# A change to a kernel

A Trainium2 kernel in raw Bass. Each change is traced through the code before it is run; then its result is given, and at the end why.

## The inputs

The reference program's inputs, by name, type and shape:

~~~text
x: float32 [8, 512, 256]
ctx_1024: float32 [8, 1601, 256]
g_xattn: float32 [2]
g_ffn: float32 [2]
L0_xattn_Wv: float32 [256, 256]
L0_xattn_Wk: float32 [256, 256]
L0_xattn_Wq: float32 [256, 256]
L0_xattn_Wo: float32 [256, 256]
L0_xattn_bo: float32 [256]
L0_ffn_Wr: float32 [256, 4]
L0_ffn_br: float32 [4]
L0_ffn_We1: float32 [4, 256, 1024]
L0_ffn_be1: float32 [4, 1024]
L0_ffn_We2: float32 [4, 1024, 256]
L0_ffn_be2: float32 [4, 256]
L1_xattn_Q_weight: float32 [256, 256]
L1_xattn_K_weight: float32 [256, 256]
L1_xattn_V_weight: float32 [256, 256]
L1_xattn_Q_A: float32 [16, 256]
L1_xattn_Q_B: float32 [256, 16]
L1_xattn_K_A: float32 [16, 256]
L1_xattn_K_B: float32 [256, 16]
L1_xattn_V_A: float32 [16, 256]
L1_xattn_V_B: float32 [256, 16]
L1_xattn_O_weight: float32 [256, 256]
L1_ffn_gamma: float32 [256]
L1_ffn_beta: float32 [256]
L1_ffn_w_q: float32 [2048, 256]
L1_ffn_keys: float32 [8, 64, 2, 128]
L1_ffn_key_in: float32 [4096, 256]
L1_ffn_key_out: float32 [4096, 256]
~~~

## The kernel

This version passes the check below. Parts that the changes do not touch are left out, as marked.

~~~python
from contextlib import ExitStack
import concourse.bass as bass
from concourse import mybir
F32 = mybir.dt.float32
BF16 = mybir.dt.bfloat16
U32 = mybir.dt.uint32
I32 = mybir.dt.int32
ALU = mybir.AluOpType
ACT = mybir.ActivationFunctionType
AX = mybir.AxisListType
P = 128
B, S, D = 8, 512, 256
KEYS = 1601
# ... lines 14 to 16 left out
KT = -(-KEYS // P)
H, DH = 16, 16
HG = 4
G = H // HG
LN_EPS = 1e-5
def key_rows(kt):
    return min(P, KEYS - kt * P)
# ... lines 24 to 26 left out
class Own:
    def __init__(self, eng, sem, i=0, per=0):
        self.eng, self.sem, self.base, self.n = eng, sem, i * per, 0
    def then(self, ins):
        self.n += 1
        ins.then_inc(self.sem, 1)
        self.eng.wait_ge(self.sem, self.base + self.n)
def gate(eng, sem):
    eng.sem_inc(sem, 1)
# ... lines 36 to 46 left out
def norm_tiles(nc, dve, own, x, out, stats, mv, ve, rstd, gates, var_ready, sd_ready, sd, done):
    gate(dve, gates)
    for q in range(QT):
        ins = nc.vector.bn_stats(stats[:, q, :], x(q))
    own.then(ins)
    gate(dve, gates)
    for q in range(QT):
        ins = nc.vector.bn_aggr(mv[:, q, :], stats[:, q, :])
    own.then(ins)
    nc.vector.tensor_scalar(ve[:, :], mv[:, :, 1], LN_EPS, None, ALU.add).then_inc(var_ready, 1)
    dve.wait_ge(*sd_ready)
    own.then(nc.vector.reciprocal(rstd[:, :], sd[:, :]))
    for q in range(QT):
        nc.vector.tensor_scalar(out(q), x(q), mv[:, q, 0:1], rstd[:, q:q + 1],
                                ALU.subtract, ALU.mult).then_inc(done, 1)
def project(nc, sem, t):
# ... lines 63 to 66 left out
    with Stage(nc, "pj") as st:
# ... lines 68 to 72 left out
        v = st.sb("v", [P, PB, G, KT, HG * DH])
# ... lines 74 to 78 left out
        own, normed, var, sdr = sem("pj_dve_own"), sem("pj_normed"), sem("pj_var"), sem("pj_sd")
# ... lines 80 to 86 left out
        with nc.Block() as block:
            @block.sync
            def _(sp):
# ... lines 90 to 95 left out
                def step(i, s, load):
                    b = i * PB + s
                    sp.wait_ge(third, (b + 1) * NCH)
                    sp.wait_ge(v_out, (b + 1) * KT + 2)
                    for part in range(3):
                        sp.dma_start(t["k_dram"][b, part].rearrange("(m p) n -> p m n", p=P),
                                     parts["k"][:, s, part, :, :]).then_inc(stored[s], 16)
                        sp.dma_start(t["q_dram"][b, part].rearrange("(m p) n -> p m n", p=P),
                                     parts["q"][:, s, part, :, :]).then_inc(stored[s], 16)
                    sp.dma_start(t["v_dram"][b].rearrange("g p n -> p g n"),
                                 v[:, s, :, :, :].rearrange("p g k c -> p g (k c)")).then_inc(stored[s], 16)
                    if load:
                        sp.wait_ge(ctx_used, b + 1)
                        sp.dma_start(ctx[:, s, :, :], t["ctxT_in"][b + PB]).then_inc(ctx_in[s], 16)
                with sp.Fori(0, B // PB - 1) as i:
                    for s in range(PB):
                        step(i, s, True)
                for s in range(PB):
                    step(B // PB - 1, s, False)
# ... lines 115 to 117 left out
            def _(pe):
                pe.wait_ge(weights, 48)
                pe.wait_ge(t["consts"], t["consts_n"])
                with pe.Fori(0, B // PB) as i:
                    for s in range(PB):
# ... lines 123 to 130 left out
                        for kt in range(KT):
                            r = key_rows(kt)
                            pe.wait_ge(v_out, b * KT + kt + 1)
                            for k in range(KC):
                                ins = nc.tensor.matmul(ps_v[0:r, (KT * s + kt) % 2, 0:D], ctx[:, s, k, kt * P:kt * P + r],
                                                       w["wv"][:, k, :], start=k == 0, stop=k == KC - 1)
                            ins.then_inc(v_mm, 1)
                        pe.wait_ge(v_mm, (b + 1) * KT)
# ... lines 139 to 154 left out
            def _(act):
                act.sem_inc(v_out, 2)
                act.wait_ge(v_clear, 1)
                with act.Fori(0, B // PB) as i:
                    for s in range(PB):
                        b = i * PB + s
                        def part1(c):
                            what, m, a, n = chunks[c]
                            act.wait_ge(mm, b * NCH + c + 1)
                            nc.scalar.activation(out_of(what, s, 0, m, a, n), ps_c[:, (NCH * s + c) % RING, 0:n],
                                                 ACT.Copy).then_inc(first, 1)
                        def part2(c):
                            what, m, a, n = chunks[c]
                            act.wait_ge(left, b * NCH + c + 1 + RING)
                            nc.scalar.activation(out_of(what, s, 1, m, a, n), rest[:, (NCH * s + c) % RING, 0:n],
                                                 ACT.Copy).then_inc(second, 1)
# ... lines 171 to 178 left out
                        for kt in range(KT):
                            r = key_rows(kt)
                            act.wait_ge(v_mm, b * KT + kt + 1)
                            nc.scalar.activation(v[0:r, s, :, kt, :],
                                                 ps_v[0:r, (KT * s + kt) % 2, 0:D].rearrange("p (g c) -> p g c", g=G),
                                                 ACT.Copy).then_inc(v_out, 1)
# ... lines 185 to 190 left out
            def _(dve):
                nc.vector.memset(v[:, :, :, KT - 1, :], 0.0).then_inc(v_clear, 1)
# ... lines 193 to 195 left out
                with dve.Fori(0, B // PB) as i:
                    for s in range(PB):
                        b = i * PB + s
                        me = Own(dve, own, b, 3)
# ... lines 200 to 208 left out
                                                    out_of(what, s, 1, m, a, n), ALU.subtract).then_inc(third, 1)
                        norm_tiles(nc, dve, me, lambda q: t["x_tile"](b * QT + q), lambda q: xn[:, s, q, :],
                                   stats, mv, ve, rstd, t["dve_gate"], var, (sdr, b + 1), sd, normed)
                        for c in range(NKC):
                            subtract1(c)
                            if c:
                                subtract2(c - 1)
                        subtract2(NKC - 1)
                        dve.wait_ge(turned, b + 1)
                        nc.vector.tensor_copy(xnT[:, s, :, :], ps_t[:, :, :]).then_inc(xnT_ready, 1)
                        for c in range(NKC, NCH):
                            subtract1(c)
                            if c > NKC:
                                subtract2(c - 1)
                        subtract2(NCH - 1)
Q_PART = [0, 1, 0, 2, 0, 1]
K_PART = [0, 0, 1, 0, 2, 1]
TERMS = DH * len(Q_PART)
STACK = TERMS + 3
def attend_heads(nc, sem, t):
    SLOTS = G
    PRING, SBANKS, MBANKS = 8, 3, 2
    NST = KT * HG
    max_jobs = [(j, q, h) for j in range(HG) for q in range(QT) for h in range(2)]
    HALF = 1024
# ... lines 234 to 239 stand in the diff
        vw = st.sb("vw", [P, 2, KT * HG, 2 * DH])
        pr = st.sb("pr", [P, PRING, S])
        pmax, nmax = st.sb("pmax", [P, HG * QT, 2]), st.sb("nmax", [P, HG * QT])
        mrest, mpart = st.sb("mrest", [HG * QT, 2, P]), st.sb("mpart", [HG * QT, 3, P], BF16)
        acc, den, o = st.sb("acc", [P, S]), st.sb("den", [P, 2, S]), st.sb("o", [P, S])
        ps_s, ps_m, ps_o = st.ps("pss", [P, SBANKS, 512]), st.ps("psm", [P, MBANKS, HALF]), st.ps("pso", [P, 512])
        kq_in, v_in = [sem(f"at_kq{s}") for s in range(SLOTS)], [sem(f"at_v{s}") for s in range(2)]
        kq_used, v_used, v_wide = sem("at_kq_used"), sem("at_v_used"), sem("at_v_wide")
# ... lines 248 to 255 stand in the diff
                def load(b, g):
                    u, v_slot = b * G + g, g % 2
                    sp.wait_ge(kq_used, u + 1)
                    for n, (kp, qp) in enumerate(zip(K_PART, Q_PART)):
                        rows = slice(g * HG * DH, (g + 1) * HG * DH)
                        sp.dma_start(ks[n * DH:(n + 1) * DH, g, :, :],
                                     t["k_dram"][b, kp, rows].rearrange("(j d) n -> d j n", d=DH)).then_inc(kq_in[g], 16)
                        sp.dma_start(qs[n * DH:(n + 1) * DH, g, :, :],
                                     t["q_dram"][b, qp, rows].rearrange("(j d) n -> d j n", d=DH)).then_inc(kq_in[g], 16)
                    sp.wait_ge(v_dense_used, u + 1)
                    sp.dma_start(vd[:, v_slot, :, :].rearrange("p a c -> p (a c)"), t["v_dram"][b, g]).then_inc(v_in[v_slot], 16)
                def rows_out(b, g):
                    u = b * G + g
                    sp.wait_ge(m_parts, u + 2)
                    for part in range(3):
                        sp.dma_start(qs[TERMS + part:TERMS + part + 1, g, :, :].rearrange("p j (q n) -> p (j q) n", n=P),
                                     mpart[:, part, :]).then_inc(m_in, 16)
                def heads_out(b, g):
                    sp.wait_ge(o_ready, b * G + g + 2)
# ... lines 275 to 302 stand in the diff
                        pe.wait_ge(kq_in[g], b * 16 * (NLOAD - 1) + 16 * (NLOAD - 1))
                        pe.wait_ge(m_parts, u + 1)
                    pe.wait_ge(m_red, u * len(max_jobs) + n + 1)
                    for a, w in spans(HALF if h == 0 else KEYS - HALF, 512):
                        ins = nc.tensor.matmul(ps_m[:, h, a:a + w], qs[0:TERMS, g, j, q * P:q * P + P],
                                               ks[0:TERMS, g, j, h * HALF + a:h * HALF + a + w], start=True, stop=True)
                    ins.then_inc(m_mm, 1)
                def turn_max(u):
                    pe.wait_ge(m_all, u + 1)
                    nc.tensor.transpose(ps_m[0:HG * QT, 0, 0:P], nmax[:, :], t["ident"][:, :]).then_inc(m_turned, 1)
                def scores(u, g, n):
                    kt, j = n // HG, n % HG
                    r = key_rows(kt)
                    pe.wait_ge(expd, u * NST + n + 1 + (SBANKS - 1 if g == n == 0 else 0))
                    nc.tensor.matmul(ps_s[0:r, (NST * g + n) % SBANKS, :], ks[:, g, j, kt * P:kt * P + r], qs[:, g, j, :],
                                     start=True, stop=True).then_inc(s_mm, 1)
                def values(u, g, n):
                    kt, j = n // HG, n % HG
                    r = key_rows(kt)
                    pe.wait_ge(expd, u * NST + n + 1 + SBANKS)
                    nc.tensor.matmul(ps_o[j * 32:(j + 1) * 32, :], vw[0:r, g % 2, kt * HG + j, :],
# ... lines 324 to 341 stand in the diff
                            pe.wait_ge(acc_out, u + 1)
                        if kt:
                            for j in range(HG):
                                values(u, g, (kt - 1) * HG + j)
                    pe.wait_ge(pv, (u + 1) * NST + PRING)
                    pe.sem_inc(kq_used, 1)
                    pe.sem_inc(v_used, 1)
                for n in range(len(max_jobs)):
                    max_product(0, 0, 0, n)
                turn_max(0)
                with pe.Fori(0, B - 1) as b:
                    for g in range(G):
                        unit(b, g, (b, g + 1) if g + 1 < G else (b + 1, 0))
                for g in range(G):
                    unit(B - 1, g, (B - 1, g + 1) if g + 1 < G else None)
# ... lines 357 to 376 stand in the diff
                        dve.wait_ge(m_mm, u * len(max_jobs) + n + 1)
                        nc.vector.tensor_reduce(pmax[:, j * QT + q, h:h + 1], ps_m[:, h, 0:w], AX.X, ALU.max).then_inc(m_red, 1)
                    dve.wait_ge(m_red, (u + 1) * len(max_jobs) + MBANKS)
                    nc.vector.tensor_reduce(nmax[:, :], pmax[:, :, :], AX.X, ALU.max, negate=True).then_inc(m_all, 1)
                    dve.wait_ge(m_turned, u + 1)
                    dve.wait_ge(m_in, u * 48 + 1)
                    me.then(nc.vector.tensor_copy(mpart[:, 0, :], ps_m[0:HG * QT, 0, 0:P]))
# ... lines 384 to 434 stand in the diff
TOK = 256
TQ = TOK // P
FULL_BLOCKS = B * S // TOK
MAX_BLOCKS = FULL_BLOCKS + E - 1
REGION = B * S + TOK
def route(nc, sem, t, st):
    NW = 6
    NOWN = 9
    with Stage(nc, "rt") as st_r:
        sb, ps = st_r.sb, st_r.ps
        oT = sb("oT", [P, 2, KC, S])
        wo, bo, one_row = sb("wo", [P, KC, D]), sb("bo", [1, D]), sb("one_row", [1, P])
        wr, br, iota = sb("wr", [P, KC, E]), sb("br", [P, E]), sb("iota", [P, E])
        base0, before_f = sb("base0", [P, E]), sb("before_f", [P, P])
        before, ones = sb("before", [P, P], BF16), sb("ones", [P, P], BF16)
        xn, xnT = sb("xn", [P, 2, QT, D]), sb("xnT", [P, KC, S])
        stats, mv = sb("stats", [P, QT, 6]), sb("mv", [P, QT, 2])
        ve, sd, rstd = sb("ve", [P, QT]), sb("sd", [P, QT]), sb("rstd", [P, QT])
        logit, top, at = sb("logit", [P, QT, 8]), sb("top", [P, QT, 8]), sb("at", [P, QT, 8], U32)
        atf, hot = sb("atf", [P, QT]), sb("hot", [P, QT + 1, E], BF16)
        place, slotf, slot = sb("place", [P, QT, E]), sb("slotf", [P, QT]), sb("slot", [P, 2, QT], U32)
        base, zeros = sb("base", [P, E]), sb("zeros", [P, TQ, D])
        rows, back = sb("rows", [P, 2, NT]), sb("back", [P, 2, NT])
        moved, step_ = sb("moved", [P, E]), sb("step", [P, E])
        count, blocks, blocks_u = sb("count", [P, E]), sb("blocks", [P, 1 + E]), sb("blocks_u", [P, E], U32)
        ps_o, ps_t = ps("pso", [P, 2, QT, D]), ps("pst", [P, KC, 512])
# ... lines 461 to 467 left out
        def steps(eng, first, step):
            first()
            with eng.Fori(0, B // 2 - 1) as i:
                for s in range(2):
                    step(i * 2 + s, s, True)
            step(B - 2, 0, True)
            step(B - 1, 1, False)
        with nc.Block() as block:
            @block.sync
            def _(sp):
# ... lines 478 to 492 left out
                with sp.Fori(1, B // 2) as i:
# ... lines 494 to 503 left out
            def _(pe):
                pe.wait_ge(w_in, 16 * (NW + 1))
                pe.wait_ge(made, 3)
                def project_heads(b, s):
                    pe.wait_ge(o_in[s], (b - s) * 8 + 16)
                    pe.wait_ge(taken, b + 1)
                    for q in range(QT):
                        for k in range(KC):
                            nc.tensor.matmul(ps_o[:, s, q, :], oT[:, s, k, q * P:q * P + P], wo[:, k, :],
                                             start=k == 0, stop=False)
                        ins = nc.tensor.matmul(ps_o[:, s, q, :], one_row[:, :], bo[:, :], start=False, stop=True)
                    ins.then_inc(projected, 1)
                def step(b, s, ahead):
                    if ahead:
                        project_heads(b + 1, 1 - s)
                    pe.wait_ge(normed, (b + 1) * QT)
                    pe.wait_ge(xnT_ready, b + 1)
                    for q in range(QT):
                        for k in range(KC):
                            ins = nc.tensor.transpose(ps_t[:, k, q * P:q * P + P], xn[:, s, q, k * P:k * P + P],
                                                      t["ident"][:, :])
                    ins.then_inc(turned, 1)
                    pe.wait_ge(xnT_ready, b + 2)
                    for q in range(QT):
                        for k in range(KC):
                            ins = nc.tensor.matmul(ps_l[:, q * E:q * E + E], xnT[:, k, q * P:q * P + P], wr[:, k, :],
                                                   start=k == 0, stop=k == KC - 1)
                    ins.then_inc(routed, 1)
                    pe.wait_ge(hot_ready, b + 2)
                    pe.wait_ge(placed, b + 1)
                    nc.tensor.matmul(ps_r[:, 0:(QT + 1) * E], before[:, :], hot[:, :, :].rearrange("p q e -> p (q e)"),
                                     start=True, stop=False)
                    for q in range(QT):
                        ins = nc.tensor.matmul(ps_r[:, (q + 1) * E:(QT + 1) * E].rearrange("p (q e) -> p q e", e=E),
                                               ones[:, :], hot[:, q:q + 1, :].broadcast_to([P, QT - q, E]),
                                               start=False, stop=q == QT - 1)
                    ins.then_inc(ranked, 1)
                steps(pe, lambda: project_heads(0, 0), step)
            @block.scalar
            def _(act):
# ... lines 544 to 546 left out
                def step(b, s, ahead):
                    act.wait_ge(turned, b + 1)
                    act.wait_ge(routed, b + 1)
                    nc.scalar.activation(xnT[:, :, :], ps_t[:, :, :], ACT.Copy).then_inc(xnT_ready, 1)
                    if ahead:
                        root(b + 1)
                act.sem_inc(xnT_ready, 1)
                act.sem_inc(routed, 1)
                steps(act, lambda: root(0), step)
            @block.vector
            def _(dve):
# ... lines 558 to 561 left out
                nc.vector.memset(ones[:, :], 1.0).then_inc(made, 1)
# ... lines 563 to 569 left out
                def residual(b, s):
                    me = Own(dve, own_a, b, 4)
                    tiles = t["x"][:, bass.ds(b * QT, QT), :]
                    dve.wait_ge(projected, b + 1)
                    me.then(nc.vector.scalar_tensor_tensor(tiles, ps_o[:, s, :, :], t["gate_x"](0), tiles,
                                                           ALU.mult, ALU.add))
# ... lines 576 to 580 left out
                def step(b, s, ahead):
                    if ahead:
                        residual(b + 1, 1 - s)
                    me = Own(dve, own_b, b, NOWN)
                    dve.wait_ge(routed, b + 2)
                    me.then(nc.vector.tensor_tensor(logit[:, :, 0:E], ps_l[:, 0:QT * E].rearrange("p (q e) -> p q e", e=E),
                                                    br[:, :].unsqueeze(1).broadcast_to([P, QT, E]), ALU.add))
                    gate(dve, t["dve_gate"])
                    for q in range(QT):
                        ins = nc.vector.max(top[:, q, :], logit[:, q, :])
                    me.then(ins)
                    gate(dve, t["dve_gate"])
                    for q in range(QT):
                        ins = nc.vector.max_index(at[:, q, :], top[:, q, :], logit[:, q, :])
                    me.then(ins)
                    me.then(nc.vector.tensor_copy(atf[:, :], at[:, :, 0]))
                    nc.vector.tensor_tensor(hot[:, 0:QT, :], iota[:, :].unsqueeze(1).broadcast_to([P, QT, E]),
                                            atf[:, :].unsqueeze(2).broadcast_to([P, QT, E]), ALU.is_equal).then_inc(hot_ready, 1)
                    dve.wait_ge(ranked, b + 1)
                    me.then(nc.vector.tensor_tensor(place[:, :, :], ps_r[:, 0:QT * E].rearrange("p (q e) -> p q e", e=E),
                                                    base[:, :].unsqueeze(1).broadcast_to([P, QT, E]), ALU.add))
                    me.then(nc.vector.tensor_tensor(place[:, :, :], place[:, :, :], hot[:, 0:QT, :], ALU.mult))
                    me.then(nc.vector.tensor_tensor(base[:, :], base[:, :], ps_r[:, QT * E:(QT + 1) * E], ALU.add))
                    me.then(nc.vector.tensor_reduce(slotf[:, :], place[:, :, :], AX.X, ALU.add))
                    nc.vector.tensor_copy(slot[:, s, :], slotf[:, :])
                    me.then(nc.vector.tensor_copy(rows[:, 0, bass.ds(b * QT, QT)], slotf[:, :]))
                    dve.sem_inc(placed, 1)
                steps(dve, lambda: residual(0, 0), step)
                me = Own(dve, own_b, B, NOWN)
# ... lines 610 to 619 left out
                me.then(nc.vector.scalar_tensor_tensor(moved[:, :], blocks[:, 0:E], -float(TOK), base0[:, :], ALU.mult, ALU.add))
                me.then(nc.vector.tensor_tensor(step_[:, 1:E], moved[:, 1:E], moved[:, 0:E - 1], ALU.subtract))
                for e in range(1, E):
                    me.then(nc.vector.tensor_scalar(rows[:, 1, :], rows[:, 0, :], float(e * REGION), step_[:, e:e + 1],
                                                    ALU.is_ge, ALU.mult))
# ... lines 625 to 628 left out
            def _(pool):
                nc.gpsimd.memset(zeros[:, :, :], 0.0).then_inc(counted, 1)
                pool.sem_inc(xn_free, 2)
                def step(b, s, ahead):
                    pool.wait_ge(placed, b + 2)
                    gate(pool, t["pool_gate"])
                    for q in range(QT):
                        nc.gpsimd.indirect_dma_start(
                            out=t["xs_rows"], out_offset=bass.IndirectOffsetOnAxis(ap=slot[:, s, q:q + 1], axis=0),
                            in_=xn[:, s, q, :], in_offset=None).then_inc(scattered, 16)
                    pool.wait_ge(scattered, b * 16 * QT + 16 * QT)
                    pool.sem_inc(xn_free, 1)
                steps(pool, lambda: None, step)
def experts(nc, sem, t):
    with Stage(nc, "ex") as stage:
# ... lines 644 to 650 left out
        HB = 4
        ps_h, ps_o, ps_t = stage.ps("psh", [P, HB, 512]), stage.ps("pso", [P, TQ, 512]), stage.ps("pst", [P, KC, TOK])
# ... lines 653 to 661 left out
        with nc.Block() as block:
            @block.sync
            def _(sp):
                sp.sem_inc(turned, 1)
                first = starts(sp)
                for e in range(E):
                    with sp.Fori(first[e], first[e + 1]) as n:
# ... lines 669 to 673 left out
            def _(pe):
# ... lines 675 to 685 left out
                for e in range(E):
                    with pe.Fori(first[e], first[e + 1]) as n:
# ... lines 688 to 693 left out
                        def down_product(c):
                            pe.wait_ge(relud, n * FC + c + 1 + HB)
                            for q in range(TQ):
                                ins = nc.tensor.matmul(ps_o[:, q, 0:D], hid[:, c, q * P:q * P + P], w2[:, e, c, :],
# ... lines 698 to 710 left out
            def _(act):
# ... lines 712 to 715 left out
                for e in range(E):
                    with act.Fori(first[e], first[e + 1]) as n:
# ... lines 718 to 726 left out
                gate(act, t["act_gate"])
            @block.vector
            def _(dve):
# ... lines 730 to 736 left out
                for e in range(E):
                    with dve.Fori(first[e], first[e + 1]) as n:
# ... lines 739 to 743 left out
                        nc.vector.tensor_tensor(y[:, :, :], ps_o[:, :, 0:D],
                                                b2[:, e, :].unsqueeze(1).broadcast_to([P, TQ, D]), ALU.add).then_inc(y_ready, 1)
def attend_wide(nc, sem, t):
    R = 16
    SCALE = 1.0 / float(D) ** 0.5
    NW = 12
    with Stage(nc, "aw") as st:
        ctxT, ctx = st.sb("ctxT", [P, KC, KEYS]), st.sb("ctx", [P, KT, D])
# ... lines 752 to 756 left out
        prob, pT, uT = st.sb("prob", [P, 2, KEYS]), st.sb("pT", [P, KT, S]), st.sb("uT", [P, KC, S])
        peak, shift, den = st.sb("peak", [P, QT]), st.sb("shift", [P, QT]), st.sb("den", [P, QT])
# ... lines 759 to 762 left out
        ps_s, ps_p, ps_w = st.ps("pss", [P, 4, 512]), st.ps("psp", [P, 2, 4, P]), st.ps("psw", [P, 2, 512])
# ... lines 764 to 766 left out
        own, normed, var, sdr = sem("aw_own"), sem("aw_normed"), sem("aw_var"), sem("aw_sd")
        wide, wide_out = sem("aw_wide"), sem("aw_wide_out")
        s_mm, peaked, expd, p_turned, p_out = (sem(f"aw_{n}") for n in ("s_mm", "peaked", "exp", "p_turned", "p_out"))
        GR = [(a, min(4, KT - a)) for a in range(0, KT, 4)]
        WIDE = 4
        with nc.Block() as block:
            @block.sync
            def _(sp):
# ... lines 775 to 779 left out
                with sp.Fori(0, B) as b:
                    sp.wait_ge(c_used, b + 1)
                    sp.dma_start(ctxT[:, :, :], t["ctxT_in"][b]).then_inc(c_in, 16)
                    sp.dma_start(ctx[:, 0:KT - 1, :], t["ctx_in"][b, 0:(KT - 1) * P].rearrange("(k p) d -> p k d", p=P))\
                        .then_inc(c_in, 16)
                    sp.dma_start(ctx[0:key_rows(KT - 1), KT - 1, :], t["ctx_in"][b, (KT - 1) * P:KEYS]).then_inc(c_in, 16)
            @block.tensor
            def _(pe):
# ... lines 788 to 803 left out
                with pe.Fori(0, B) as b:
# ... lines 805 to 819 left out
                    def score_rows(q):
                        pe.wait_ge(expd, b * QT + q + 1)
                        for n, (a, w) in enumerate(KEY_SPANS):
                            for k in range(KC):
                                ins = nc.tensor.matmul(ps_s[:, n, 0:w], gT[:, k, q * P:q * P + P], ctxT[:, k, a:a + w],
                                                       start=k == 0, stop=k == KC - 1)
                        ins.then_inc(s_mm, 1)
                    def turn_probs(q):
                        pe.wait_ge(expd, b * QT + q + 2)
                        for n, (a, m) in enumerate(GR):
                            u = (b * QT + q) * len(GR) + n
                            pe.wait_ge(p_out, u + 1)
                            for kt in range(a, a + m):
                                r = key_rows(kt)
                                ins = nc.tensor.transpose(ps_p[0:r, n % 2, kt - a, :], prob[:, q % 2, kt * P:kt * P + r],
# ... lines 835 to 842 left out
                    for m in range(KC):
                        for kt in range(KT):
                            r = key_rows(kt)
                            ins = nc.tensor.matmul(ps_w[:, m, :], ctx[0:r, kt, m * P:m * P + P], pT[0:r, kt, :],
                                                   start=kt == 0, stop=kt == KT - 1)
# ... lines 848 to 856 left out
            def _(act):
                act.sem_inc(expd, 1)
                with act.Fori(0, B) as b:
                    act.wait_ge(var, b + 1)
                    nc.scalar.activation(sd[:, :], ve[:, :], ACT.Sqrt).then_inc(sdr, 1)
                    for q in range(QT):
# ... lines 863 to 865 left out
                        nc.scalar.activation(prob[:, q % 2, :], ps_s[:, :, :].rearrange("p a n -> p (a n)")[:, 0:KEYS],
                                             ACT.Exp, bias=shift[:, q:q + 1], scale=SCALE,
                                             accum_out=den[:, q:q + 1]).then_inc(expd, 1)
            @block.vector
            def _(dve):
# ... lines 871 to 881 left out
                with dve.Fori(0, B) as b:
                    me = Own(dve, own, b, 4 + QT + 2)
                    dve.wait_ge(y_in, b * 16 * QT + 16 * QT)
                    tiles = t["x"][:, bass.ds(b * QT, QT), :]
                    me.then(nc.vector.scalar_tensor_tensor(tiles, y[:, :, :], t["gate_f"](0), tiles, ALU.mult, ALU.add))
# ... lines 887 to 893 left out
                    def find_peak(q):
                        dve.wait_ge(s_mm, b * QT + q + 1)
                        me.then(nc.vector.tensor_reduce(peak[:, q:q + 1],
                                                        ps_s[:, :, :].rearrange("p a n -> p (a n)")[:, 0:KEYS],
                                                        AX.X, ALU.max))
                        nc.vector.tensor_scalar(shift[:, q:q + 1], peak[:, q:q + 1], -SCALE, None,
                                                ALU.mult).then_inc(peaked, 1)
                    def probs_out(q):
                        for n, (a, m) in enumerate(GR):
                            u = (b * QT + q) * len(GR) + n
                            r = key_rows(a + m - 1)
# ... lines 905 to 913 left out
                    dve.wait_ge(expd, (b + 1) * QT + 1)
                    me.then(nc.vector.reciprocal(fac[:, :], den[:, :]))
                    me.then(nc.vector.tensor_scalar(fac[:, :], fac[:, :], t["gate_x"](1), None, ALU.mult))
                    dve.wait_ge(wide, b * WIDE + 4)
                    for q in range(QT):
                        ins = nc.vector.scalar_tensor_tensor(t["x_tile"](b * QT + q),
                                                             ps_w[:, q // 2, (q % 2) * D:(q % 2) * D + D],
                                                             fac[:, q:q + 1], t["x_tile"](b * QT + q), ALU.mult, ALU.add)
                    ins.then_inc(wide_out, 1)
            @block.gpsimd
            def _(pool):
                with pool.Fori(0, B) as b:
                    pool.wait_ge(y_used, b + 1)
                    gate(pool, t["pool_gate"])
                    nc.gpsimd.tensor_copy(slot[:, :], t["slots"][:, bass.ds(b * QT, QT)]).then_inc(slot_ready, 1)
                    pool.wait_ge(slot_ready, b + 1)
                    gate(pool, t["pool_gate"])
# ... lines 931 to 934 left out
MH, NK, KD = 8, 64, 128
TOP = 8
# ... lines 937 to 943 left out
def memory_keys(nc, sem, t, mk, scale, offset):
    PH = 2 * MH
    with Stage(nc, "mk") as st:
# ... lines 947 to 953 left out
        w_in, own, normed, var, sdr = sem("mk_w"), sem("mk_own"), sem("mk_normed"), sem("mk_var"), sem("mk_sd")
# ... lines 955 to 958 left out
        with nc.Block() as block:
            @block.sync
            def _(sp):
# ... lines 962 to 966 left out
                with sp.Fori(0, B // 2) as i:
# ... lines 968 to 977 left out
            def _(pe):
# ... lines 979 to 986 left out
                with pe.Fori(0, B // 2) as i:
# ... lines 988 to 996 left out
            def _(act):
                for n, (m, c) in enumerate(HALVES):
                    act.wait_ge(k_mm, n + 1)
                    nc.scalar.activation(mk[:, m, c * 512:c * 512 + 512], ps_k[:, n % 2, :], ACT.Copy).then_inc(k_out, 1)
                with act.Fori(0, B // 2) as i:
                    for s in range(2):
# ... lines 1003 to 1007 left out
                        nc.scalar.activation(xnT[:, s, :, :], ps_t[:, s, :, :], ACT.Copy).then_inc(copied, 1)
# ... lines 1009 to 1011 left out
            def _(dve):
                with dve.Fori(0, B // 2) as i:
                    for s in range(2):
                        b = 2 * i + s
                        me = Own(dve, own, b, 3)
# ... lines 1017 to 1019 left out
                        gate(dve, t["dve_gate"])
# ... lines 1021 to 1024 left out
                me = Own(dve, own, B, 3)
# ... lines 1026 to 1032 left out
                me.then(nc.vector.reciprocal(rstd[:, 0:KC], sd[:, 0:KC]))
                me.then(nc.vector.tensor_tensor(scale[:, :], rstd[:, 0:KC], gamma[:, :], ALU.mult))
                me.then(nc.vector.tensor_tensor(offset[:, :], bmv[:, :, 0], scale[:, :], ALU.mult))
                me.then(nc.vector.tensor_tensor(offset[:, :], beta[:, :], offset[:, :], ALU.subtract))
def memory_tiles(nc, sem, t, out, mk, scale, offset):
# ... lines 1038 to 1042 left out
    with Stage(nc, "mt") as st:
# ... lines 1044 to 1056 left out
        diff, ew, den, w, wr = (st.sb("diff", [P, MH, TOP]), st.sb("ew", [P, MH, TOP]), st.sb("den", [P, 2, MH]),
# ... lines 1058 to 1070 left out
        u_mm, final, o_stored = sem("mt_u_mm"), sem("mt_final"), [sem("mt_o0"), sem("mt_o1")]
        own_s, own_h = sem("mt_own_select"), sem("mt_own_hot")
        NSEL, NHOT = 17, 2
        def steps(eng, first, step):
            first()
            with eng.Fori(0, NT // 2 - 1) as i:
                for off in range(2):
                    step(i, off, 2)
            for off in range(2):
                step(NT // 2 - 1, off, 1 - off)
        with nc.Block() as block:
            @block.sync
            def _(sp):
                for dst, name in ((iota_f, "m_iota"), (key_in, "m_in"), (key_out, "m_out"), (iota8, "m_iota8")):
                    sp.dma_start(dst.ap(), t[name + "_in"]).then_inc(w_in, 16)
                for s in range(2):
                    sp.sem_inc(o_stored[s], 1)
                def load(i, off):
                    n = 2 * i + off
                    sp.dma_start(xr[:, off % 2, :], t["x_dram"][n]).then_inc(xr_in[off % 2], 16)
                def first():
                    load(0, 0)
                    load(0, 1)
                def step(i, off, ahead):
                    n = 2 * i + off
                    sp.wait_ge(final, n + 2)
                    sp.dma_start(t["out_tiles"][n], o[:, off, :]).then_inc(o_stored[off], 16)
                    if ahead == 2:
                        load(i, off + 2)
                steps(sp, first, step)
                for s in range(2):
                    sp.wait_ge(o_stored[s], 16 * (NT // 2) + 1)
            @block.gpsimd
            def _(pool):
                def token_rows(i, off):
                    n, s = 2 * i + off, off % 2
                    if off > 1:
                        pool.wait_ge(d_mm, (n - 1) * ND)
                        gate(pool, t["pool_gate"])
# ... lines 1110 to 1113 left out
                    gate(pool, t["pool_gate"])
                    for k in range(KC):
                        ins = nc.gpsimd.tensor_scalar(xb[:, s, k, :], xl[:, s, k, :], scale[:, k:k + 1], offset[:, k:k + 1],
                                                      ALU.mult, ALU.add)
# ... lines 1118 to 1120 left out
                with pool.Fori(0, NT // 2 - 1) as i:
# ... lines 1122 to 1124 left out
            def _(pe):
# ... lines 1126 to 1139 left out
                def turn_picks(i, off, ahead):
# ... lines 1141 to 1143 left out
                    gate(pe, t["pe_gate"])
# ... lines 1145 to 1191 left out
                def step(i, off, ahead):
                    for c in range(2):
                        if ahead == 2:
                            half_scores(i, off + 2, c)
                        scatter(i, off, c)
                    if ahead:
                        turn_picks(i, off + 1, min(ahead - 1, 1))
                        dense_in(i, off + 1)
                    dense_out(i, off)
                steps(pe, first, step)
            @block.scalar
            def _(act):
                act.sem_inc(g_out, 2)
                def scores_out(i, off):
                    n = 2 * i + off
                    for c in range(2):
# ... lines 1208 to 1210 left out
                        nc.scalar.activation(sims[:, c * MH:(c + 1) * MH, :].rearrange("p h k -> p (h k)"), ps_sim,
                                             ACT.Copy).then_inc(sim_out, 1)
                def exps(i, off):
                    act.wait_ge(diff_ready, 2 * i + off + 1)
                    nc.scalar.activation(ew[:, :, :], diff[:, :, :], ACT.Exp).then_inc(weighed, 1)
# ... lines 1216 to 1223 left out
                def first():
                    scores_out(0, 0)
                    exps(0, 0)
                    scores_out(0, 1)
                    gelus(0, 0)
                    exps(0, 1)
                def step(i, off, ahead):
                    if ahead == 2:
                        scores_out(i, off + 2)
                    if ahead:
                        gelus(i, off + 1)
                    if ahead == 2:
                        exps(i, off + 2)
                steps(act, first, step)
            @block.vector
            def _(dve):
# ... lines 1240 to 1315 left out
                def weigh(i, off):
                    n = 2 * i + off
                    dve.wait_ge(g_out, (n + 1) * ND + 2)
                    for tb in range(HT // TB):
                        for h in range(2):
# ... lines 1321 to 1323 left out
                            nc.vector.tensor_tensor(gv, ps_c[:, h, tb % 2, :].rearrange("p (n y) -> p n y", y=YH), gv,
                                                    ALU.mult).then_inc(w_out, 1)
                def finish(i, off):
                    n = 2 * i + off
                    dve.wait_ge(u_mm, n + 2)
                    dve.wait_ge(xr_in[off], 16 * i + 16)
                    dve.wait_ge(o_stored[off], 16 * i + 1)
                    nc.vector.scalar_tensor_tensor(o[:, off, :], ps_u[:, 0:D], t["gate_f"](1), xr[:, off, :],
                                                   ALU.mult, ALU.add).then_inc(final, 1)
# ... lines 1333 to 1336 left out
                def step(i, off, ahead):
                    weigh(i, off)
                    if ahead:
                        one_hots(i, off + 1)
                    if ahead == 2:
                        select(i, off + 2)
                    finish(i, off)
                steps(dve, first, step)
def build(nc, ins, out, debug=None):
    with ExitStack() as ctx:
        def sem(name):
            return ctx.enter_context(nc.semaphore(name))
# ... lines 1349 to 1358 left out
        t = {
# ... lines 1360 to 1370 left out
            "dve_gate": sem("dve_gate"), "pool_gate": sem("pool_gate"),
# ... lines 1372 to 1459 left out
~~~

## The check

Each version is built for the chip and then run in the instruction-level simulator with its race detector on. The run must end, and the outputs must be finite and agree with the reference within bounds. A version can fail by a data race, a semaphore race, a deadlock, NaN or inf, wrong values, a read of memory that it has not written, or a refusal by the build. The simulator fills memory that was never written with NaN and refuses most reads of bytes that still belong to an earlier tile. The race detector takes semaphore waits and drains, with what follows from them, as order. Queue order serves between TensorE's matmuls and transposes, except in the row-tile case below; on another engine it does not order a compute instruction's write after an earlier compute instruction's read, whatever the distance. It also counts as data races, when nothing orders them, two engines on one PSUM bank and 32-partition quadrant, reads included; two matmuls from different row tiles of one tiling mode into one bank and quadrant; and two Pool instructions in which different Q7 cores both read or both write the same 16 partitions, the cores being counted from each operand's start partition. A wait on an engine's compute instruction covers its earlier compute instructions. Most reads of SBUF or PSUM bytes last written under another tensor's name are refused, padding included.

## Change 1, to the kernel above

~~~diff
--- before.py
+++ after.py
@@ -234,6 +234,8 @@
     SCALE = 1.0 / float(D) ** 0.5
     UNITS = B * G
     NLOAD = 2 * len(Q_PART) + 1
+    MAX_SPREAD = 3 * NST // 4
+    TURN_AT = MAX_SPREAD // HG + 1
     with Stage(nc, "at") as st:
         ks, qs = st.sb("ks", [STACK, SLOTS, HG, KEYS], BF16), st.sb("qs", [STACK, SLOTS, HG, S], BF16)
         vd = st.sb("vd", [P, 2, KT * HG, DH])
@@ -248,8 +250,8 @@
         v_dense_used, v_ones = sem("at_v_dense_used"), sem("at_v_ones")
         s_mm, expd, pv = sem("at_scores"), sem("at_exp"), sem("at_pv")
         m_mm, m_red, m_all, m_turned, m_parts, m_in = (sem(f"at_max_{n}") for n in ("mm", "red", "all", "turned", "parts", "in"))
-        own, acc_out, o_ready, o_stored, ones = (sem(f"at_{n}") for n in ("own", "acc_out", "o_ready", "o_stored", "ones"))
-        OWN = 6
+        own, acc_out, o_ready, o_stored, ones, inverted = (
+            sem(f"at_{n}") for n in ("own", "acc_out", "o_ready", "o_stored", "ones", "inverted"))
         with nc.Block() as block:
             @block.sync
             def _(sp):
@@ -275,28 +277,27 @@
                     for j in range(HG):
                         sp.dma_start(t["o_dram"][b, (g * HG + j) * DH:(g * HG + j + 1) * DH],
                                      o[j * 32:j * 32 + DH, :]).then_inc(o_stored, 16)
-                def step(b, g, last):
-                    if not last or g == 0:
-                        load(*((b, 3) if g == 0 else (b + 1, g - 1)))
-                    if not last or g + 1 < G:
-                        rows_out(*((b, g + 1) if g + 1 < G else (b + 1, 0)))
-                    heads_out(b, g)
                 sp.sem_inc(m_in, 1)
                 sp.sem_inc(o_stored, 1)
                 for g in range(G - 1):
                     load(0, g)
                 rows_out(0, 0)
+                load(0, G - 1)
+                rows_out(0, 1)
                 with sp.Fori(0, B - 1) as b:
                     for g in range(G):
-                        step(b, g, False)
+                        load(b + 1, g)
+                        rows_out(*((b, g + 2) if g + 2 < G else (b + 1, g + 2 - G)))
+                        heads_out(b, g)
                 for g in range(G):
-                    step(B - 1, g, True)
+                    if g + 2 < G:
+                        rows_out(B - 1, g + 2)
+                    heads_out(B - 1, g)
                 sp.wait_ge(o_stored, 1 + UNITS * HG * 16)
             @block.tensor
             def _(pe):
                 pe.sem_inc(kq_used, SLOTS)
                 pe.sem_inc(pv, PRING)
-                pe.wait_ge(ones, 1)
                 def max_product(b, g, u, n):
                     j, q, h = max_jobs[n]
                     if n == 0:
@@ -324,18 +325,18 @@
                                      pr[0:r, (NST * g + n) % PRING, :], start=kt == 0, stop=kt == KT - 1).then_inc(pv, 1)
                 def unit(b, g, nxt):
                     u = b * G + g
+                    pe.wait_ge(ones, g + 1)
                     pe.wait_ge(m_in, u * 48 + 49)
                     done = 0
                     for kt in range(KT + 1):
                         for j in range(HG):
                             if kt < KT:
                                 scores(u, g, kt * HG + j)
-                            if nxt is not None and j in (0, 2) or kt == KT:
-                                todo = min(len(max_jobs), -(-len(max_jobs) * (2 * kt + j // 2 + 1) // (2 * KT - 3)))
-                                while nxt is not None and done < todo:
-                                    max_product(nxt[0], nxt[1], nxt[0] * G + nxt[1], done)
-                                    done += 1
-                        if nxt is not None and kt == KT - 1:
+                            todo = min(len(max_jobs), -(-len(max_jobs) * (HG * kt + j + 1) // MAX_SPREAD))
+                            while nxt is not None and done < todo:
+                                max_product(nxt[0], nxt[1], nxt[0] * G + nxt[1], done)
+                                done += 1
+                        if nxt is not None and kt == TURN_AT:
                             turn_max(nxt[0] * G + nxt[1])
                         if kt == 1:
                             pe.wait_ge(v_wide, u + 1)
@@ -357,20 +358,33 @@
             @block.scalar
             def _(act):
                 act.sem_inc(expd, SBANKS)
-                with act.Fori(0, B) as b:
+                act.sem_inc(acc_out, 1)
+                def exps(u, g, tiles):
+                    for n in tiles:
+                        r = key_rows(n // HG)
+                        act.wait_ge(pv, u * NST + n + 1)
+                        act.wait_ge(s_mm, u * NST + n + 1)
+                        nc.scalar.activation(pr[0:r, (NST * g + n) % PRING, :], ps_s[0:r, (NST * g + n) % SBANKS, :],
+                                             ACT.Exp, scale=SCALE).then_inc(expd, 1)
+                def sums_out(u):
+                    act.wait_ge(pv, (u + 1) * NST + PRING)
+                    act.wait_ge(o_ready, u + 1)
+                    nc.scalar.activation(acc[:, :], ps_o[:, :], ACT.Copy).then_inc(acc_out, 1)
+                exps(0, 0, range(HG))
+                with act.Fori(0, B - 1) as b:
                     for g in range(G):
-                        for n in range(NST):
-                            u, r = b * G + g, key_rows(n // HG)
-                            act.wait_ge(pv, u * NST + n + 1)
-                            act.wait_ge(s_mm, u * NST + n + 1)
-                            nc.scalar.activation(pr[0:r, (NST * g + n) % PRING, :], ps_s[0:r, (NST * g + n) % SBANKS, :],
-                                                 ACT.Exp, scale=SCALE).then_inc(expd, 1)
+                        exps(b * G + g, g, range(HG, NST))
+                        exps(b * G + g + 1, (g + 1) % G, range(HG))
+                        sums_out(b * G + g)
+                for g in range(G):
+                    exps((B - 1) * G + g, g, range(HG, NST))
+                    if g + 1 < G:
+                        exps((B - 1) * G + g + 1, g + 1, range(HG))
+                    sums_out((B - 1) * G + g)
             @block.vector
             def _(dve):
-                nc.vector.memset(ks[TERMS:STACK, :, :, :], 1.0).then_inc(ones, 1)
                 dve.sem_inc(m_red, MBANKS)
-                for credit in (acc_out, m_parts, o_ready):
-                    dve.sem_inc(credit, 1)
+                dve.sem_inc(m_parts, 1)
                 def maxima(u, me):
                     for n, (j, q, h) in enumerate(max_jobs):
                         w = HALF if h == 0 else KEYS - HALF
@@ -384,51 +398,55 @@
                     me.then(nc.vector.tensor_tensor(mrest[:, 0, :], ps_m[0:HG * QT, 0, 0:P], mpart[:, 0, :], ALU.subtract))
                     me.then(nc.vector.tensor_copy(mpart[:, 1, :], mrest[:, 0, :]))
                     nc.vector.tensor_tensor(mpart[:, 2, :], mrest[:, 0, :], mpart[:, 1, :], ALU.subtract).then_inc(m_parts, 1)
-                def finish(u, me):
+                def invert(u, me):
+                    dve.wait_ge(acc_out, u + 2)
                     dve.wait_ge(o_ready, u + 1)
-                    dve.wait_ge(pv, (u + 1) * NST + PRING)
-                    nc.vector.tensor_copy(acc[:, :], ps_o[:, :]).then_inc(acc_out, 1)
-                    dve.wait_ge(acc_out, u + 2)
                     gate(dve, t["dve_gate"])
                     me.then(nc.vector.stream_shuffle(den[:, 0, :], acc[:, :], [DH + r % DH for r in range(32)]))
-                    me.then(nc.vector.reciprocal(den[:, 1, :], den[:, 0, :]))
-                    dve.wait_ge(o_stored, u * 16 * HG + 1)
-                    nc.vector.tensor_tensor(o[:, :], acc[:, :], den[:, 1, :], ALU.mult).then_inc(o_ready, 1)
-                maxima(0, Own(dve, own))
-                with dve.Fori(0, B - 1) as b:
-                    for g in range(G):
-                        u = b * G + g
-                        me = Own(dve, own, u, 5)
-                        me.n = 3
-                        maxima(u + 1, me)
-                        finish(u, me)
-                for g in range(G):
-                    u = (B - 1) * G + g
-                    me = Own(dve, own, u, 5)
-                    me.n = 3
-                    if g + 1 < G:
-                        maxima(u + 1, me)
-                    finish(u, me)
+                    nc.vector.reciprocal(den[:, 1, :], den[:, 0, :]).then_inc(inverted, 1)
+                OWN_MAX, OWN = 3, 3 + 1
+                for u in range(2):
+                    maxima(u, Own(dve, own, u, OWN_MAX))
+                with dve.Fori(1, UNITS - 1) as u:
+                    me = Own(dve, own, u, OWN)
+                    me.n = 2 * OWN_MAX - OWN
+                    maxima(u + 1, me)
+                    invert(u - 1, me)
+                me = Own(dve, own, UNITS - 1, OWN)
+                me.n = 2 * OWN_MAX - OWN
+                for u in range(UNITS - 2, UNITS):
+                    invert(u, me)
             @block.gpsimd
             def _(pool):
-                nc.gpsimd.memset(vw[:, :, :, :], 1.0).then_inc(v_ones, 1)
                 pool.sem_inc(v_used, 2)
                 pool.sem_inc(v_dense_used, 2)
+                pool.sem_inc(o_ready, 1)
+                nc.gpsimd.memset(vw[:, :, :, :], 1.0).then_inc(v_ones, 1)
                 pool.wait_ge(v_ones, 1)
-                def spread(b, g):
-                    u = b * G + g
-                    pool.wait_ge(v_in[g % 2], (b * 2 + g // 2 + 1) * 16)
+                for s in range(SLOTS):
+                    nc.gpsimd.memset(ks[TERMS:STACK, s, :, :], 1.0).then_inc(ones, 1)
+                    pool.wait_ge(ones, s + 1)
+                def spread(i, s):
+                    u = 2 * i + s
+                    pool.wait_ge(v_in[s], i * 16 + 16)
                     pool.wait_ge(v_used, u + 1)
                     gate(pool, t["pool_gate"])
-                    nc.gpsimd.tensor_copy(vw[:, g % 2, :, 0:DH], vd[:, g % 2, :, :]).then_inc(v_wide, 1)
+                    nc.gpsimd.tensor_copy(vw[:, s, :, 0:DH], vd[:, s, :, :]).then_inc(v_wide, 1)
                     pool.wait_ge(v_wide, u + 1)
                     pool.sem_inc(v_dense_used, 1)
+                def divide(u):
+                    pool.wait_ge(inverted, u + 1)
+                    pool.wait_ge(o_stored, u * 16 * HG + 1)
+                    gate(pool, t["pool_gate"])
+                    nc.gpsimd.tensor_tensor(o[:, :], acc[:, :], den[:, 1, :], ALU.mult).then_inc(o_ready, 1)
                 spread(0, 0)
-                with pool.Fori(0, B - 1) as b:
-                    for g in range(G):
-                        spread(*((b, g + 1) if g + 1 < G else (b + 1, 0)))
-                for g in range(1, G):
-                    spread(B - 1, g)
+                spread(0, 1)
+                with pool.Fori(1, UNITS // 2) as i:
+                    for s in range(2):
+                        spread(i, s)
+                        divide(2 * i + s - 2)
+                for u in range(UNITS - 2, UNITS):
+                    divide(u)
 E = 4
 F = 4 * D
 FC = F // P
~~~

### Trace

1. The hunks in order.
 - Constants: `MAX_SPREAD = 3*52//4 = 39`, `TURN_AT = 39//4 + 1 = 10`.
 - Semaphores: `inverted` is new; `OWN` moves into the vector block.
 - SP: `load`, `rows_out` and `heads_out` are reordered; `kq_used`, `m_in` and `o_stored` are touched.
 - PE: the single `ones` wait moves into `unit` as `ones >= g+1`; max products are spread over 39 score slots, with the turn at kt 10.
 - ACT: four exps of the next unit run ahead, and ACT now copies `ps_o` to `acc` (`acc_out`).
 - DVE: `finish` becomes `invert`, one unit later; `own` is recounted.
 - Pool: the ones rows of `ks`, `spread` regrouped by pairs, and a new `divide` writing `o` (`o_ready`).

2. Max schedule. There are 4·4·2 = 32 jobs. At kt 0, j 0, todo = ceil(32/39) = 1; at kt 0, j 3, ceil(128/39) = 4; at kt 9, j 2, the slot is 39 and todo = 32. `turn_max` at kt 10 therefore follows all 32 products. The next unit's first product waits `m_parts`, so it cannot overwrite the `ps_m` half that DVE still reads for `mpart`.

3. SP order. The prologue does loads 0, 1, 2, rows 0, load 3, rows 1. Trip u does `load(u+4)`, `rows_out(u+2)`, `heads_out(u)`. Could rows 1 block unit 0? Unit 0 needs `m_in >= 49`, supplied by rows 0. It then runs the products of unit 1 from `kq_in[1]`, already loaded, so maxima(1) raises `m_parts` to 3 and rows 1 goes. `load(0,3)` needs `v_dense_used >= 4`, which is two credits plus spreads 0 and 1; both need only `v_used` credits and loads 0 and 1. Trip 0: `load(4)` waits `kq_used >= 5`, that is unit 0 finished. Rows 2 waits for maxima(2) in unit 1, which needs rows 1, already sent. In the tail, g = 0 and 1 send rows 30 and 31; the loop's last trip sent row 29 and loaded unit 31. All 32 units are covered once.

4. Overwrites by those DMAs. `load(u+4)` reuses slot u%4 after `kq_used` shows unit u done, with its max products earlier on PE. `rows_out(u+2)` writes partitions 96..98 of the slot last read by unit u-2, also covered. `mpart` is rewritten only after `m_in >= u*48+1`, hence after the previous three row DMAs landed. That same wait stops two row batches mixing in `m_in`.

5. Ones rows. Pool fills `ks[96:99]` slot by slot, waiting `ones >= s+1` each time. PE waits `ones >= g+1` before scores of slot g. The products before that read only `0:TERMS`, so no unwritten row is read. Core numbering: the memset starts at partition 96, so core 0 writes there, whereas full tiles use core 6. `pool.wait_ge(v_ones, 1)` before and the `ones` wait after separate the two kinds.

6. ACT ring. Can the four early exps stall before `sums_out(u)`? Exp 3 of unit u+1 needs `pv >= (u+1)*52+4`, that is 48 values of unit u, issued within kt 12. Scores 0..3 of unit u+1 need rows u+1 and old exps only, and PE waits `v_wide` and `acc_out` only at kt 1. Score 7 needs exp 4, which follows `sums_out(u)` on ACT; that copy needs all values of unit u (`pv`) and `o_ready >= u+1`, so divide(u-1). The chain for divide(u-1) must be followed.

7. Chain of divide(u-1): `inverted >= u` comes from invert(u-1), after maxima(u+1), which unit u produced. It needs `acc_out >= u+1`, from sums_out(u-1) near the start of unit u, and `o_ready >= u`, from divide(u-2). On Pool it follows spread(u+1), which needs unit u-1 done and load(u+1), sent at trip u-3. `o_stored >= (u-1)*64+1` needs heads u-2, sent in trip u-2, before rows u+1 in trip u-1. Nothing there depends on sums_out(u), so no cycle forms. Trip u-2's `load(u+2)` also needs spread(u), which on Pool comes after divide(u-3); that divide needs heads u-4, older still.

8. DVE ahead of unit u+1's products: the previous trip's invert(u-1) must finish before maxima(u+2) starts, and PE may stall on `m_red` meanwhile. By step 7 invert(u-1) needs only sums_out(u-1) and divide(u-2), both free of unit u+1. At the start, maxima(0) and maxima(1) run back to back, then trip u=1 does maxima(2) and invert(0).

9. `own` count: `maxima` has three `me.then` and `invert` one. The prologue reaches 6. Trip u=1: base 4, n starts at 2, so 7..10; u=2 starts from 8+2 = 10; u=30 ends at 126. The final object has base 124+2 = 126, and the two inverts give 127 and 128. Every wait equals the true count.

10. `acc`, `den`, `o` reuse. `sums_out(u)` writes `acc` after divide(u-1), which itself followed the shuffle through `inverted`. `invert(u)` waits `o_ready >= u+1` before either half of `den` is rewritten, so divide(u-1)'s read and the older reciprocal's read are closed. The reciprocal reads a shuffle that `me.then` waited for. `o` is overwritten only after its four stores landed; `heads_out` waits `o_ready >= u+2`, the credit plus u+1 divides.

11. PSUM. `ps_o` is read by ACT after `pv` and rewritten by PE after `acc_out >= u+1`, so one engine holds that bank at a time. The Trainium skill's PSUM page says that GpSimd cannot touch PSUM; `divide` takes only `acc`, `den` and `o`, all `st.sb`. The banks stay 3 + 4 + 1 = 8.

12. Ring indices. `pr` uses 52g+n mod 8; 208 is a multiple of 8, so the run-ahead slot continues the ring. `ps_s` mod 3 restarts per batch at bank 0, the bank of index 207; the unchanged `SBANKS - 1` term at g == n == 0 waits for every earlier exp. Exps keep their numeric order on ACT, so `expd` counts mean the same tiles.

13. Pool pairs. `spread` for unit 2i+s waits `v_in[s] >= 16(i+1)` and `v_used` for unit u-2; parity of u equals that of g. Divides 0..29 run in the loop and 30, 31 after it. Their operands and the spreads' start at partition 0, so cores match across Pool instructions.

14. Weighing. No wait lacks its increment, and each new write has a closed reader. The riskiest access is ACT's copy into the single `acc` while the older unit is being divided on Pool; `act.wait_ge(o_ready, u + 1)` closes it, and the chain in step 7 shows that this wait is always met. The forecast is a pass.

Verdict before the run: it passes the check (chance of passing: 88 in 100).

### Result

The version passed the check.

## Why change 1 passed

A near version failed with a data race:

~~~text
PsumBankConflict: PSUM bank conflict (core 0): Activation READ(at_pss) and the earlier PE WRITE(at_pss) both use PSUM bank 1, partitions 0-31, and nothing orders them: the earlier instruction is PE instruction #1177 and engine Activation is only synchronized with PE instructions through #1174.
Prior Instruction I-1617 :  PE Matmult wait:S[at_exp]>=R[PE_tmp_1614] out=[dt.float32@at_pss_set+512:[[1536, 128], [1, 512]]] in=[dt.bfloat16@at_qs_set+512:[[8192, 99], [1, 512]], dt.bfloat16@at_ks_set+1601:[[25616, 99], [1, 128]]] start_tensor_calc=True stop_tensor_calc=True tile_size=(128, 128) tile_position=(0, 0)  update:S[at_scores]++1
[cut]
~~~

From that version to this one:

~~~diff
--- before.py
+++ after.py
@@ -375,5 +375,5 @@
                     for g in range(G):
                         exps(b * G + g, g, range(HG, NST))
-                        exps(b * G + g + 1, g + 1, range(HG))
+                        exps(b * G + g + 1, (g + 1) % G, range(HG))
                         sums_out(b * G + g)
                 for g in range(G):
~~~

The easiest place to break is where ACT runs four exps into the next unit across a batch boundary. PE picks the score bank by `(NST * g + n) % SBANKS`, with g restarting at 0, so the next batch's scores 0 to 3 go to banks 0, 1, 2, 0. ACT must pass the same g, and `exps(b * G + g + 1, (g + 1) % G, range(HG))` does so at g = 3.

The near version passed 4: (52·4 + 0) mod 3 = 1, so exp 0 would read bank 1. Its wait, `s_mm >= u * NST + n + 1`, covers score 0 only, while score 1 may be writing bank 1. The message shows a PE write at `at_pss` offset 512, with `ks` offset 1601, which is j = 1: score 1 of slot 0. The reader is likely exp 0, which the message does not name. The `pr` ring hides the mistake, since 208 mod 8 = 0.

The rule comes from the message and the check: two engines on one bank and quadrant need an order. The Trainium skill's PSUM page describes the same collision on the chip. PE's side of the restart is closed by `SBANKS - 1 if g == n == 0`, which makes score 0 wait for every earlier exp.

The trace in hindsight. The forecast was right. Step 12 came nearest to the deciding place: it has PE restarting at bank 0 and index 207 in bank 0, both correct. It never quotes `(g + 1) % G`, the line that makes ACT restart too, so the risk is only half closed; step 14 names the `acc` copy as riskiest instead.

Step 6 is false at "need rows u+1 and old exps only". With three credits, score 3 waits for `expd` of (u+1)·52 + 4, which includes exp 0 of its own unit, and scores 1 to 3 also sit behind max products on PE. The conclusion stands, because exp 0 precedes `sums_out(u)` and step 8 follows DVE.

The pass settles the deadlock doubts of steps 3, 6, 7 and 8 in the simulator; a chip was not run.

To carry over. When a consumer is made to run ahead into the next loop iteration, compute its ring index at the wrap for every ring and compare it with the producer's: here 208 is a multiple of 8 but not of 3, so only the `ps_s` ring exposes a missing `% G`.
